# A change to a kernel

A Trainium2 kernel in raw Bass. Each change is traced through the code before it is run; then its result is given, and at the end why.

## The kernel

This version passes the check below. Parts that the changes do not touch are left out, as marked.

~~~python
from contextlib import ExitStack
import concourse.bass as bass
from concourse import mybir
P = 128
CH = 4
SRC = CH
NB = 8
REL = 16
PARTS = 3
LN_EPS = 1e-5
SKIP = 1 << 20
SLOTS = 4
PAIR = 2
# ... lines 14 to 21 left out
def need(eng, sem, count):
    if isinstance(count, int) and count <= 0:
        return
    eng.wait_ge(sem, count)
class Chain:
    def __init__(self, eng, sem):
        self.eng, self.sem, self.count, self.base = eng, sem, 0, 0
    def mark(self, ins):
        ins.then_inc(self.sem, 1)
        self.count += 1
        return self.count
    def need(self, at):
        self.eng.wait_ge(self.sem, self.base + at)
    def link(self, ins):
        self.need(self.mark(ins))
def run_steps(eng, plan, step, chain=None, marks=()):
    marks = list(marks)
    for first, last, looped in plan:
        if not looped:
            for s in range(first, last + 1):
                step(0, s)
            continue
        assert first % SLOTS == 0 and (last - first + 1) % SLOTS == 0
        loops = (last - first + 1) // SLOTS
        with eng.Fori(0, loops) as i:
            if chain:
                before, base, per_pass = chain.count, chain.base, marks.pop(0)
                chain.base = i * per_pass + base
            for c in range(first, first + SLOTS):
                step(i, c)
        if chain:
            assert chain.count - before == per_pass, ("marks in a pass", chain.count - before)
            chain.base = base + (loops - 1) * per_pass
def gnn_kernel(nc, x, src_cols, dst_cols, dst_next_cols, dst_rows, dst_prev_rows, type_line,
               weight_cols, pool_w, pool_b, ln_pool_g, ln_pool_b, final_w, final_b, ln_final_g, ln_final_b,
               coeff_raw, weight, comp, bias, out):
    N, D = x.shape
    TILES = src_cols.shape[1]
    EP = TILES * P
    ROWS = CH * P
    DENSE = -(-N // ROWS)
    TAIL = (N - (DENSE - 1) * ROWS) // CH
    EDGE = -(-TILES // CH)
    GROUPS = DENSE + EDGE
    LAST_TILES = TILES - (EDGE - 1) * CH
    PAIRS = TILES // PAIR
    assert DENSE == TILES and D == P and (N - (DENSE - 1) * ROWS) % CH == 0 and TILES % PAIR == 0
    LAST_A = GROUPS + 6
    LOOP_A = 2 * SLOTS
    LOOP_A_END = LOOP_A + (DENSE - 2 - LOOP_A) // SLOTS * SLOTS
    LOOP_E = -(-(DENSE + 7) // SLOTS) * SLOTS
    LOOP_E_END = LOOP_E + (GROUPS - 1 - LOOP_E) // SLOTS * SLOTS
    PLAN_A = [(0, LOOP_A - 1, False), (LOOP_A, LOOP_A_END - 1, True), (LOOP_A_END, LOOP_E - 1, False),
# ... lines 75 to 80 left out
    mask_line = nc.dram_tensor("mask_line", [1, TILES * P], U8).ap()
    x_dst_table = nc.dram_tensor("x_dst_table", [P, TILES * D], F32).ap()
    with ExitStack() as ctx:
        def sb(name, shape, dt=F32):
            return ctx.enter_context(nc.sbuf_tensor(name, shape, dt))
        def sem(name):
            return ctx.enter_context(nc.semaphore(name))
# ... lines 88 to 99 stand in the diff
        comp_rest = sb("comp_rest", [PARTS * REL, 2, NB])
        comp_rep = sb("comp_rep", [PARTS * REL, NB, P], BF16)
        part_mask = sb("part_mask", [P, 2, PARTS])
        rel_id = sb("rel_id", [PARTS * REL, 1])
        one = sb("one", [P, 1])
        soft = sb("soft", [P, 6])
        src_i = sb("src_i", [P, TILES], I32)
# ... lines 107 to 112 left out
        e_weight = sb("e_weight", [P, TILES])
        inv_deg = sb("inv_deg", [P, TILES])
        same_prev = sb("same_prev", [P, EP], U8)
        onehot = sb("onehot", [PARTS * REL, EP], BF16)
        d_cur = sb("d_cur", [TILES, P], I32)
        d_prev = sb("d_prev", [TILES, P], I32)
        carry = sb("carry", [1, 3, P])
        carry_col = sb("carry_col", [TILES, 1])
        same_rows = sb("same_rows", [TILES, P], U8)
        rows = sb("rows", [P, SLOTS, CH + 1, D])
        x_dst = sb("x_dst", [P, SLOTS, D])
        xT = sb("xT", [P, 2, CH + 1, D])
        hp = sb("hp", [P, D])
        pooled = sb("pooled", [P, 2, D])
        work = sb("work", [P, 8 * CH, D])
        agg_now = sb("agg_now", [P, 2, CH, D])
        outb = sb("outb", [P, 2, CH, D])
        junk = sb("junk", [P, 2, CH, D], BF16)
        bn = sb("bn", [P, 2 * CH + 1, 6])
        st = sb("st", [P, 8, 3 * CH + 1])
        ysq = sb("ysq", [P, 2, CH])
        agg_all = sb("agg_all", [P, EDGE * CH, D])
        y_root = sb("y_root", [P, EDGE * CH * D])
        w_raw = y_root[:, 0:12 * D].rearrange("p (w d) -> p w d", w=12)
        zero = hp
        x1 = work[:, 0:2 * CH, :].rearrange("p (b c) d -> p b c d", b=2)
        x1T = work[:, 2 * CH:4 * CH, :].rearrange("p (b c) d -> p b c d", b=2)
# ... lines 140 to 145 stand in the diff
        y_rows = agg_now[:, 1, :, :].rearrange("p (b t) d -> p b t d", b=2)
        ps = ctx.enter_context(nc.psum_tensor("ps", [P, 8, 512], F32))
# ... lines 148 to 160 stand in the diff
        S = {n: sem(n) for n in names}
        def sems(name, n):
            return [sem(f"{name}{j}") for j in range(n)]
        rows_in, dst_in, src_in = sems("rows_in", SLOTS), sems("dst_in", SLOTS), sems("src_in", SLOTS)
        dst_stored = sems("dst_stored", SLOTS)
        x1_stored, x1_scattered, out_stored = sems("x1_stored", 2), sems("x1_scattered", 2), sems("out_stored", 2)
        x1_in, out_scattered = sems("x1_in", SLOTS), sems("out_scattered", SLOTS)
        full = (DENSE - 1) * ROWS
# ... lines 169 to 175 stand in the diff
        RES, ROOT = CH + 1, 2 * CH + 1
        def cols(a, b):
            return slice(a * D, b * D)
        def is_group(c, k):
            return 0 <= c - k < GROUPS
        def is_dense(c, k):
            return 0 <= c - k < DENSE
        def is_tile(c, k):
            return 0 <= c - k < TILES
# ... lines 185 to 189 left out
        def _(sp):
            def load(i, c):
                g, slot = SLOTS * i + c, c % SLOTS
                flat = rows[:, slot, 0:CH, :].rearrange("p c d -> p (c d)")
                if c == DENSE - 1:
                    into, of = flat[0:TAIL], x_tail
                elif c < DENSE:
                    into, of = flat, x_groups[g]
                elif c == GROUPS - 1:
                    into, of = flat[:, 0:LAST_TILES * D], x_dst_table[:, (g - DENSE) * CH * D:TILES * D]
# ... lines 200 to 211 stand in the diff
            sp.dma_start(same_prev[:, :], mask_line.broadcast_to([P, EP])).then_inc(S["masks_in"], 16)
            sp.dma_start(w_raw[:, W_BASE:W_BASE + NB, :], weight[0:NB].rearrange("b k n -> k b n")) \
                .then_inc(S["bases_in"], 16)
            def step(i, c):
                s = SLOTS * i + c
                b = c % 2
                if is_tile(c, 0):
                    slot = c % SLOTS
                    sp.wait_ge(dst_in[slot], 16 * since(i, c + SLOTS, slot, SLOTS))
                    sp.dma_start(x_dst_table[:, bass.ds(s * D, D)], x_dst[:, slot, :]).then_inc(dst_stored[slot], 16)
                if c + 1 in (DENSE, DENSE + 2):
                    for j in range(SLOTS):
                        sp.wait_ge(dst_stored[j], 16 * (len(range(j, TILES, SLOTS)) - (c + 1 == DENSE)))
                if is_group(c, -1):
                    need(sp, S["dve_v"], s - 2)
                    load(i, c + 1)
                if c == LOOP_E_END:
                    sp.wait_ge(S["act_a"], c)
                    sp.dma_start(types[0:PARTS * REL, 0:EARLY], type_line[:, 0:EARLY].broadcast_to([PARTS * REL, EARLY])) \
                        .then_inc(S["types_in"], 16)
                if c == GROUPS:
                    sp.wait_ge(S["act_a"], GROUPS)
                    sp.dma_start(types[0:PARTS * REL, EARLY:EP], type_line[:, EARLY:EP].broadcast_to([PARTS * REL, EP - EARLY])) \
                        .then_inc(S["types_in"], 16)
                if is_dense(c, 4):
                    sp.wait_ge(S["act_x"], s - 3)
                    b_ = x1[:, b, :, :].rearrange("p c d -> p (c d)")
                    tail = c - 4 == DENSE - 1
                    sp.dma_start(x1_tail if tail else x1_groups[s - 4], b_[0:TAIL] if tail else b_) \
                        .then_inc(x1_stored[b], 16)
                if is_dense(c, 7):
                    sp.wait_ge(S["act_o"], s - 6)
                    b_ = outb[:, b, :, :].rearrange("p c d -> p (c d)")
                    tail = c - 7 == DENSE - 1
                    sp.dma_start(out_tail if tail else out_groups[s - 7], b_[0:TAIL] if tail else b_) \
                        .then_inc(out_stored[b], 16)
            run_steps(sp, PLAN_A, step)
        @block.gpsimd
        def _(pool):
            pool.memset(zero[:, :], 0.0).then_inc(S["const_ready"], 1)
            pool.memset(one[:, :], 1.0).then_inc(S["const_ready"], 1)
            pool.memset(ones3[:, :], 1.0).then_inc(S["const_ready"], 1)
# ... lines 254 to 260 left out
            pool.wait_ge(S["index_in"], 16 * 2)
# ... lines 262 to 271 left out
                t, slot = SLOTS * i + c, c % SLOTS
                fetch((idx[:, slot, 0:1], src_i[:, bass.ds(t, 1)]), (idx[:, slot, 1:2], dst_i[:, bass.ds(t, 1)]))
                pool.wait_ge(S["idx_ready"], 2 * t + 2)
                indirect(rows[:, slot, SRC, :], None, x[:, :], by(slot, 0)).then_inc(src_in[slot], 16)
                indirect(x_dst[:, slot, :], None, x[:, :], by(slot, 1)).then_inc(dst_in[slot], 16)
            gather(0, 0)
            gather(0, 1)
# ... lines 279 to 284 stand in the diff
                    pool.tensor_tensor(q, q, vec_raw[:, BET_P, :], ALU.add).then_inc(S["pool_p"], 1)
                if is_dense(c, 1):
                    pool.wait_ge(S["dve_t"], s)
                    h = hn[:, (c - 1) % SLOTS, :, :]
                    pool.tensor_tensor(h, h, vec_raw[:, BET_F:BET_F + 1, :].broadcast_to([P, CH, D]),
                                       ALU.add).then_inc(S["pool_b"], 1)
                if is_tile(c, -2):
                    slot = (c + 2) % SLOTS
                    need(pool, S["pe_a"], s - 1)
# ... lines 294 to 296 left out
                if is_group(c, 4) and not is_dense(c, 4):
                    n = LAST_TILES if c - 4 == GROUPS - 1 else CH
                    if c - 4 == DENSE:
                        pool.wait_ge(S["scat_ready"], 1)
                        for j in range(2):
                            pool.wait_ge(x1_stored[j], 16 * (DENSE // 2))
                    slot, d = c % SLOTS, s - 4 - DENSE
# ... lines 304 to 306 left out
                    for m in range(n):
                        indirect(x1_table[:, :], by(slot, m), x1[:, b, m, :], None).then_inc(x1_scattered[b], 16)
            run_steps(pool, PLAN_A, step)
            n_even = len([g for g in range(EDGE) if (g + DENSE + 4) % 2 == 0])
            for b, n in ((0, n_even), (1, EDGE - n_even)):
                short = (GROUPS + 3) % 2 == b
                pool.wait_ge(x1_scattered[b], 16 * (n * CH - (CH - LAST_TILES) * short))
            for j in range(2):
                pool.wait_ge(out_stored[j], 16 * (DENSE // 2))
# ... lines 316 to 326 left out
            def step_c(i, c):
# ... lines 328 to 343 left out
                if out_:
                    for n in range(PAIR):
                        indirect(out[:, :], by(slot, PAIR + n), outb[:, c % 2, PAIR * (c // 2 % 2) + n, :], None) \
                            .then_inc(out_scattered[slot], 16)
            run_steps(pool, PLAN_C, step_c)
            for j in range(SLOTS):
                pool.wait_ge(out_scattered[j], 16 * PAIR * len(range(j, PAIRS, SLOTS)))
        @block.tensor
        def _(pe):
            pe.wait_ge(S["ident_ready"], 1)
            pe.wait_ge(S["const_ready"], N_CONST)
            pe.wait_ge(S["setup_dve"], 1)
# ... lines 356 to 374 stand in the diff
                    pe.transpose(PT, pooled[:, 1 - b, :], ident[:, :]).then_inc(S["pe_cp"], 1)
# ... lines 376 to 381 stand in the diff
                    pe.wait_ge(S["act_x"], s - 4)
                    need(pe, S["act_c"], s - 5)
                    for m in range(CH):
                        last = pe.transpose(VT[:, cols(m, m + 1)], x1[:, 1 - b, m, :], ident[:, :])
                    last.then_inc(S["pe_c"], 1)
                if is_group(c, 0):
                    need(pe, S["act_a"], s)
                    pe.wait_ge(rows_in[slot], 16 * since(i, c + SLOTS, slot, SLOTS))
                    if is_tile(c, 0):
                        pe.wait_ge(src_in[slot], 16 * since(i, c + SLOTS, slot, SLOTS))
                    for m in range(CH + 1 if is_tile(c, 0) else CH):
                        last = pe.transpose(XT[:, cols(m, m + 1)], rows[:, slot, m, :], ident[:, :])
                    last.then_inc(S["pe_a"], 1)
                if is_group(c, 6):
                    pe.wait_ge(S["act_c"], s - 5)
                    need(pe, S["act_o"], s - 7)
                    pe.matmul(Y[b], ones3[:, :], bias3[:, 1, :], start=True, stop=False, skip_group_check=True)
                    for m in range(CH):
                        last = pe.matmul(Y[b][:, cols(m, m + 1)], x1T[:, 1 - b, m, :], w_cen[:, W_ROOT, :],
                                         start=False, stop=True, skip_group_check=True)
                    last.then_inc(S["pe_d"], 1)
                if c in degree_products:
                    degree_products[c]()
            def ends():
                pe.wait_ge(S["deg_dve"], 1)
                pe.matmul(GT[0:1, 0:TILES], seg[:, 1, P - 1:P], ident[0:TILES, 0:TILES], start=True, stop=True)
                pe.matmul(GT[0:1, P:P + TILES], seg[:, 2, P - 1:P], ident[0:TILES, 0:TILES], start=True, stop=True) \
                    .then_inc(S["deg_pe"], 1)
            def carries():
                pe.wait_ge(S["deg_dve"], 2)
                pe.matmul(GT[0:TILES, 0:1], carry[0:1, 2, 0:TILES], one[0:1, 0:1], start=True, stop=True) \
                    .then_inc(S["deg_pe"], 1)
            def to_columns():
                pe.wait_ge(S["deg_dve"], 3)
                pe.transpose(GT[:, 0:TILES], seg[:, 4, :], ident[0:TILES, 0:TILES]).then_inc(S["deg_pe"], 1)
            degree_products = {0: ends, 1: carries, 2: to_columns}
            run_steps(pe, PLAN_A, step)
            pe.wait_ge(S["act_o"], GROUPS)
            pe.wait_ge(S["dve_scan"], TILES)
            pe.wait_ge(S["dve_t"], GROUPS)
            pe.wait_ge(S["onehot"], 2)
            def step_c(i, c):
                s = SLOTS * i + c
                slot, b = c % SLOTS, c % 2
                if 0 <= c - 2 < PAIRS:
                    pe.wait_ge(S["dve_prod"], PAIR * (s - 1))
                    need(pe, S["dve_sum"], s - 4)
                    for m in range(NB):
                        last = pe.matmul(MT[b][:, 0:PAIR * D], w_cen[:, W_BASE + m, :],
                                         prod[:, b, m, :, :].rearrange("p t d -> p (t d)"),
                                         start=(m == 0), stop=(m == NB - 1))
                    last.then_inc(S["pe_m"], 1)
                if c < PAIRS:
                    need(pe, S["act_g"], s)
                    pe.wait_ge(x1_in[slot], 16 * PAIR * since(i, c + SLOTS, slot, SLOTS))
                    for n in range(PAIR):
                        last = pe.transpose(GT[:, cols(n, n + 1)], rows[:, slot, n, :], ident[:, :])
                    last.then_inc(S["pe_g"], 1)
                def coefficients(n):
                    if c < PAIRS:
                        need(pe, S["dve_prod"], PAIR * (s - 1) + n + 1)
                        for m in range(NB):
                            last = pe.matmul(CB[n][:, cols(m, m + 1)], comp_rep[:, m, :],
                                             onehot[:, bass.ds((s * PAIR + n) * P, P)], start=True, stop=True,
                                             skip_group_check=True)
                        last.then_inc(S["pe_cb"], 1)
                coefficients(0)
                if 0 <= c - 3 < PAIRS:
                    pe.wait_ge(S["dve_sum"], s - 2)
                    need(pe, S["dve_y"], s - 3)
                    for n in range(PAIR):
                        last = pe.transpose(ST[:, cols(n, n + 1)], sums[:, 1 - b, n, :], ident[:, :])
                    last.then_inc(S["pe_s"], 1)
                coefficients(1)
            run_steps(pe, PLAN_C, step_c)
        @block.scalar
# ... lines 458 to 467 stand in the diff
            act.wait_ge(S["soft_dve"], 1)
            nc.scalar.activation(soft[:, 2:3], soft[:, 1:2], ACT.Exp, scale=-1.0).then_inc(S["soft_act"], 1)
            act.wait_ge(S["soft_act"], 1)
            nc.scalar.activation(soft[:, 3:4], soft[:, 2:3], ACT.Ln, bias=1.0).then_inc(S["soft_act"], 1)
            def step(i, c):
                s = SLOTS * i + c
                b = c % 2
                if is_group(c, 5):
                    act.wait_ge(S["pe_c"], s - 4)
                    need(act, S["pe_d"], s - 6)
                    nc.scalar.copy(x1T[:, b, :, :].rearrange("p c d -> p (c d)"), VT).then_inc(S["act_c"], 1)
# ... lines 479 to 486 stand in the diff
                        nc.scalar.copy(agg_now[:, b, :, :], agg_all[:, bass.ds((s - DENSE) * CH, CH), :])
                    nc.scalar.copy(xT[:, b, 0:n, :].rearrange("p c d -> p (c d)"), XT[:, cols(0, n)]) \
                        .then_inc(S["act_a"], 1)
                if 1 <= c <= GROUPS + 3:
                    act.wait_ge(S["dve_q"], s)
                    if is_group(c, 8):
                        act.wait_ge(S["act_o"], s - 7)
                    nc.scalar.activation(st[:, 7, :], st[:, 6, :], ACT.Sqrt).then_inc(S["act_q"], 1)
                if is_group(c, 4):
                    act.wait_ge(S["dve_m"], s - 3)
                    need(act, S["pe_c"], s - 5)
                    if is_dense(c, 6):
                        act.wait_ge(x1_stored[b], 16 * since(i, c, 4 + b, 2))
                    elif is_group(c, 6):
                        act.wait_ge(x1_scattered[b], 16 * CH * since(i, c, DENSE + 4 + (b + DENSE + 4) % 2, 2))
                    for m in range(CH):
                        last = nc.scalar.activation(x1[:, b, m, :], hn[:, (c - 4) % SLOTS, m, :], ACT.Identity,
                                                    bias=st[:, 3, m:m + 1], scale=st[:, 7, RES + m:RES + m + 1])
                    last.then_inc(S["act_x"], 1)
                if is_dense(c, 6):
                    act.wait_ge(S["pe_d"], s - 5)
                    need(act, S["dve_q"], s - 1)
                    for m in range(CH):
                        last = nc.scalar.activation(junk[:, b, m, :], Y[b][:, cols(m, m + 1)], ACT.Square,
                                                    accum_out=ysq[:, b, m:m + 1])
                    last.then_inc(S["act_y"], 1)
                if is_dense(c, 7):
                    act.wait_ge(S["act_q"], s)
                    if c >= 9:
                        act.wait_ge(out_stored[b], 16 * since(i, c, 8 - b, 2))
                    for m in range(CH):
                        last = nc.scalar.activation(outb[:, b, m, :], Y[1 - b][:, cols(m, m + 1)], ACT.Copy,
                                                    scale=st[:, 7, ROOT + m:ROOT + m + 1])
                    last.then_inc(S["act_o"], 1)
                elif is_group(c, 7):
                    act.wait_ge(S["pe_d"], s - 6)
                    nc.scalar.copy(y_root[:, bass.ds((s - 7 - DENSE) * CH * D, CH * D)], Y[1 - b]) \
                        .then_inc(S["act_o"], 1)
            run_steps(act, PLAN_A, step)
            def step_c(i, c):
                s = SLOTS * i + c
                b = c % 2
                if c < PAIRS:
                    act.wait_ge(S["pe_g"], s + 1)
                    need(act, S["dve_prod"], PAIR * (s - 1))
                    nc.scalar.copy(xT[:, b, 0:PAIR, :].rearrange("p c d -> p (c d)"), GT[:, 0:PAIR * D]) \
                        .then_inc(S["act_g"], 1)
                if 0 <= c - 4 < PAIRS:
                    act.wait_ge(S["dve_r"], s - 3)
                    need(act, S["act_out"], s - 4)
                    nc.scalar.activation(st[:, 7, 0:PAIR], st[:, 6, 0:PAIR], ACT.Sqrt).then_inc(S["act_r"], 1)
# ... lines 538 to 540 left out
                    for n in range(PAIR):
                        last = nc.scalar.activation(outb[:, b, PAIR * (c // 2 % 2) + n, :], y_rows[:, b, n, :],
                                                    ACT.Copy, scale=st[:, 7, n:n + 1])
                    last.then_inc(S["act_out"], 1)
            run_steps(act, PLAN_C, step_c)
        @block.vector
        def _(dve):
            own = Chain(dve, S["dve_own"])
# ... lines 549 to 562 stand in the diff
                own.link(dve.tensor_scalar(mean, mean, 1.0 / D, None, ALU.mult))
                own.mark(dve.tensor_tensor(to, of, mean.unsqueeze(2).broadcast_to([P, n, D]), ALU.subtract))
            dve.wait_ge(S["const_ready"], N_CONST)
            for k in range(PARTS):
                own.mark(dve.tensor_scalar(part_mask[:, 0, k:k + 1], part_id[:, :], float(k), None, ALU.is_equal))
            own.mark(dve.tensor_scalar(part_mask[:, 1, 0:1], part_id[:, :], float(REL), None, ALU.is_lt))
            own.mark(dve.tensor_scalar(part_mask[:, 1, 2:3], part_id[:, :], float(2 * REL), None, ALU.is_ge))
            own.link(dve.tensor_scalar(part_mask[:, 1, 1:2], part_id[:, :], float(REL), None, ALU.is_ge))
            own.mark(dve.tensor_tensor(part_mask[:, 1, 1:2], part_mask[:, 1, 1:2], part_mask[:, 1, 2:3],
                                       ALU.subtract))
            def split3(value, parts, rem, masks, n):
                own.link(dve.tensor_copy(parts[0], value))
                own.link(dve.tensor_tensor(rem[0], value, parts[0], ALU.subtract))
                own.link(dve.tensor_copy(parts[1], rem[0]))
                own.link(dve.tensor_tensor(rem[1], rem[0], parts[1], ALU.subtract))
                own.link(dve.tensor_copy(parts[2], rem[1]))
                own.link(dve.tensor_scalar(rem[0], parts[0], masks[0:n, 0:1], None, ALU.mult))
# ... lines 580 to 599 stand in the diff
            K3 = PARTS * REL
            def tile_ends():
                dve.wait_ge(S["deg_pe"], 1)
                own.mark(dve.tensor_scalar(carry[:, 0, 0:TILES], GT[0:1, 0:TILES], 1.0, None, ALU.add))
                own.link(dve.tensor_copy(carry[:, 1, 0:TILES], GT[0:1, P:P + TILES]))
                dve.tensor_tensor_scan(carry[:, 2, 1:TILES], carry[:, 1, 0:TILES - 1], carry[:, 0, 0:TILES - 1], 0.0,
                                       ALU.mult, ALU.add).then_inc(S["deg_dve"], 1)
            def inverse_degrees():
                dve.wait_ge(S["deg_pe"], 2)
                own.link(dve.tensor_copy(carry_col[:, :], GT[0:TILES, 0:1]))
                own.link(dve.scalar_tensor_tensor(pos, run, carry_col[:, 0:1], pos, ALU.mult, ALU.add))
                own.link(dve.tensor_scalar(deg, pos, 1.0, None, ALU.add))
                dve.reciprocal(seg[:, 4, :], deg).then_inc(S["deg_dve"], 1)
            def degree_columns():
                dve.wait_ge(S["deg_pe"], 3)
                dve.tensor_copy(inv_deg[:, :], GT[:, 0:TILES]).then_inc(S["deg_dve"], 1)
                dve.wait_ge(S["index_in"], 16 * 2)
                dve.wait_ge(S["edges_in"], 16 * (1 + PARTS))
                own.link(dve.tensor_tensor(same_next[:, :], dst_i[:, :], dst_n[:, :], ALU.is_equal))
                dve.scalar_tensor_tensor(scat_i[:, :], same_next[:, :], float(SKIP), dst_i[:, :],
                                         ALU.mult, ALU.add).then_inc(S["scat_ready"], 1)
# ... lines 621 to 626 stand in the diff
                own.link(dve.tensor_scalar(rel_id[:, :], part_mask[0:K3, 1, 1:2], -float(REL), part_id[0:K3, :],
                                           ALU.mult, ALU.add))
                own.link(dve.scalar_tensor_tensor(rel_id[:, :], part_mask[0:K3, 1, 2:3], -float(2 * REL),
                                                  rel_id[:, :], ALU.mult, ALU.add))
            def one_hot(a, z, loads):
# ... lines 632 to 639 stand in the diff
                own.mark(dve.scalar_tensor_tensor(st[:, 1, a:b], m2e, D * LN_EPS, m2o, ALU.add, ALU.add))
                return at
            def spread(a, b):
                return own.mark(dve.scalar_tensor_tensor(st[:, 2, a:b], st[:, 0, a:b], 0.25, st[:, 0, a:b],
                                                         ALU.mult, ALU.mult))
# ... lines 645 to 657 stand in the diff
                                                              vec_cen[:, 2, :], ALU.mult, ALU.add))
                if is_tile(c, 2):
                    if c == 2:
                        dve.wait_ge(S["masks_in"], 16)
                    dve.wait_ge(S["pe_cp"], s - 1)
                    need(dve, S["dve_scan"], s - 2)
                    first = 0.0 if c == 2 else agg_line[:, bass.ds((s - 2) * P - 1, 1)]
                    dve.tensor_tensor_scan(agg_line[:, bass.ds((s - 2) * P, P)], same_prev[:, bass.ds((s - 2) * P, P)],
                                           PT, first, ALU.mult, ALU.max).then_inc(S["dve_scan"], 1)
                if is_tile(c, 1):
                    own.need(hp_at)
                    own.mark(dve.bn_stats(bn[:, SRC, :], hp[:, :]))
                def residual_stats(a, z):
                    if is_group(c, 3):
                        if a == 0:
                            own.need(before_residual)
                            dve.wait_ge(S["dve_v"], s - 2)
                        for m in range(a, z):
# ... lines 676 to 681 stand in the diff
                        own.mark(dve.tensor_tensor(st[:, 3, RES:ROOT], bn[:, RES:ROOT, 1], bn[:, RES:ROOT, 4],
                                                   ALU.add))
                    before_residual = own.count
                    own.need(at)
                    at = spread(0, ROOT)
                    if is_dense(c, 7):
                        dve.wait_ge(S["act_y"], s - 6)
                        own.mark(dve.tensor_scalar(st[:, 5, ROOT:ROOT + CH], ysq[:, 1 - b, :], 1.0 / D, LN_EPS,
                                                   ALU.mult, ALU.add))
# ... lines 691 to 695 left out
                    n = ROOT + CH if is_dense(c, 7) else ROOT
                    dve.reciprocal(st[:, 6, 0:n], st[:, 5, 0:n]).then_inc(S["dve_q"], 1)
                if is_group(c, 2) and not is_dense(c, 2):
                    h = hn[:, (c - 2) % SLOTS, :, :]
                    dve.wait_ge(S["dve_t"], s - 1)
                    beta_at = own.mark(dve.tensor_tensor(
                        h, h, vec_raw[:, BET_F:BET_F + 1, :].broadcast_to([P, CH, D]), ALU.add))
                residual_stats(2, CH)
                if is_group(c, 2):
                    if is_dense(c, 2):
                        dve.wait_ge(S["pool_b"], s - 1)
                    else:
                        own.need(beta_at)
                    h = hn[:, (c - 2) % SLOTS, :, :].rearrange("p c d -> p (c d)")
                    dve.scalar_tensor_tensor(
                        h, h, 0.0, rows[:, (c - 2) % SLOTS, 0:CH, :].rearrange("p c d -> p (c d)"),
                        ALU.max, ALU.add).then_inc(S["dve_v"], 1)
                if 1 <= c <= GROUPS + 3:
                    dve.wait_ge(S["act_q"], s)
                if is_group(c, 4):
                    dve.scalar_tensor_tensor(st[:, 3, 0:CH], st[:, 3, RES:ROOT], -0.5, st[:, 7, RES:ROOT],
                                             ALU.mult, ALU.mult).then_inc(S["dve_m"], 1)
                if is_group(c, 1):
                    if is_tile(c, 1):
                        need(dve, S["pe_cp"], s - 2)
# ... lines 721 to 727 stand in the diff
                        if m < CH - 1:
                            own.mark(last)
# ... lines 730 to 736 stand in the diff
                s = SLOTS * i + c
                b = c % 2
                last_pair = 0 <= c - 4 < PAIRS
                def product(n):
                    if 0 <= c - 1 < PAIRS:
                        dve.wait_ge(S["pe_cb"], PAIR * (s - 1) + n + 1)
                        if n == 0:
                            dve.wait_ge(S["act_g"], s)
                            need(dve, S["pe_m"], s - 3)
                        dve.tensor_tensor(prod[:, 1 - b, :, n, :], CB[n].rearrange("p (m d) -> p m d", m=NB),
                                          xT[:, 1 - b, n:n + 1, :].broadcast_to([P, NB, D]), ALU.mult) \
                           .then_inc(S["dve_prod"], 1)
                if last_pair:
                    dve.wait_ge(S["pe_s"], s - 3)
                    need(dve, S["act_out"], s - 5)
                    for n in range(PAIR):
                        t = (s - 4) * PAIR + n
                        last = dve.scalar_tensor_tensor(y_rows[:, b, n, :], ST[:, cols(n, n + 1)],
                                                        inv_deg[:, bass.ds(t, 1)], y_root[:, bass.ds(t * D, D)],
                                                        ALU.mult, ALU.add)
                    last.then_inc(S["dve_y"], 1)
                    dve.wait_ge(S["dve_y"], s - 3)
                    for n in range(PAIR):
                        at = own.mark(dve.bn_stats(bn[:, n, :], y_rows[:, b, n, :]))
# ... lines 761 to 764 left out
                if 0 <= c - 3 < PAIRS:
# ... lines 766 to 769 left out
                    dve.tensor_tensor_scan(sums[:, 1 - b, :, :].rearrange("p t d -> p (t d)"),
                                           same_prev[:, bass.ds((s - 3) * PAIR * P, PAIR * P)],
                                           MT[1 - b][:, 0:PAIR * D], first, ALU.mult, ALU.add) \
# ... lines 773 to 777 left out
                if last_pair:
# ... lines 779 to 781 left out
                    dve.reciprocal(st[:, 6, 0:PAIR], st[:, 5, 0:PAIR]).then_inc(S["dve_r"], 1)
            run_steps(dve, PLAN_C, step_c, own, (SLOTS * 6,))
def kernel(x, src, dst, edge_type_16, edge_weight, L0_gnn_pool_w, L0_gnn_pool_b, L0_gnn_ln_pool_g,
# ... lines 785 to 790 left out
    N, E = x.shape[0], src.shape[0]
# ... lines 792 to 797 left out
    arrays = {
# ... lines 799 to 805 left out
        "weight_cols": by_tile(line(edge_weight, 0)),
        "pool_w": L0_gnn_pool_w, "pool_b": L0_gnn_pool_b, "ln_pool_g": L0_gnn_ln_pool_g,
        "ln_pool_b": L0_gnn_ln_pool_b, "final_w": L0_gnn_final_w, "final_b": L0_gnn_final_b,
        "ln_final_g": L0_gnn_ln_final_g, "ln_final_b": L0_gnn_ln_final_b, "coeff_raw": L0_gnn_coeff_raw,
        "weight": L1_gnn_weight, "comp": L1_gnn_comp, "bias": L1_gnn_bias,
# ... lines 811 to 822 left out
~~~

## The check

Each version is built for the chip and then run in the instruction-level simulator with its race detector on. The run must end, and the outputs must be finite and agree with the reference within bounds. A version can fail by a data race, a semaphore race, a deadlock, NaN or inf, wrong values, a read of memory that it has not written, or a refusal by the build. The simulator fills memory that was never written with NaN and refuses most reads of bytes that still belong to an earlier tile.

## Change 1, to the kernel above

~~~diff
--- before.py
+++ after.py
@@ -88,12 +88,10 @@
         ident = sb("ident", [P, P])
         part_id = sb("part_id", [P, 1])
         row_mean = sb("row_mean", [P, 16])
-        w_cen = sb("w_cen", [P, 12, D])
+        w_cen = sb("w_cen", [P, 13, D])
         vec_raw = sb("vec_raw", [P, 7, D])
         vec_cen = sb("vec_cen", [P, 3, D])
-        split = sb("split", [PARTS, PARTS, 2 * D], BF16)
-        rest = sb("rest", [PARTS, 2, 2 * D])
-        bias3 = sb("bias3", [PARTS, 2, CH * D], BF16)
+        bias3 = sb("bias3", [PARTS, 3, CH * D], BF16)
         ones3 = sb("ones3", [PARTS, P], BF16)
         comp_raw = sb("comp_raw", [PARTS * REL, NB])
         comp_split = sb("comp_split", [PARTS * REL, PARTS, NB], BF16)
@@ -140,6 +138,8 @@
         hn = work[:, 4 * CH:8 * CH, :].rearrange("p (b c) d -> p b c d", b=4)
         agg_line = agg_all[:, :, :].rearrange("p t d -> p (t d)")
         types = agg_line.bitcast(I32)
+        biases, rest = outb[0:PARTS, 0, 0:3, :], outb[0:PARTS, 1, :, :]
+        split = x1[0:PARTS, :, :, :].rearrange("p b c d -> p (b c d)").bitcast(BF16)
         seg = agg_now[0:TILES, :, :, :].rearrange("p b c d -> p (b c) d")
         prod = work[:, :, :].rearrange("p (b m t) d -> p b m t d", b=2, m=NB)
         sums = agg_now[:, 0, :, :].rearrange("p (b t) d -> p b t d", b=2)
@@ -148,13 +148,14 @@
         def banks(a, n):
             return ps[:, a:a + n, :].rearrange("p b n -> p (b n)")
         XT, H = banks(0, 2), [banks(2, 1), banks(3, 1)]
+        HD, HG = H
         VT, HE, PT = banks(4, 1), ps[:, 5, 0:D], ps[:, 5, D:2 * D]
         Y = [banks(6, 1), banks(7, 1)]
         CB = [banks(0, 2), banks(2, 2)]
         GT, MT, ST = banks(4, 1), [banks(5, 1), banks(6, 1)], banks(7, 1)
-        names = ("weights_in", "bases_in", "rows_of_dst_in", "index_in", "edges_in", "mask_made", "mask_stored",
+        names = ("weights_in", "soft_in", "vectors_in", "bases_in", "rows_of_dst_in", "index_in", "edges_in", "mask_made", "mask_stored",
                  "masks_in", "types_in", "onehot", "const_ready", "ident_ready", "scat_ready",
-                 "setup_dve", "bases_dve", "soft_dve", "soft_act", "pe_a", "act_a", "pe_b", "pe_e", "dve_q", "act_q", "dve_m",
+                 "setup_dve", "bases_dve", "soft_dve", "soft_act", "pe_a", "act_a", "pe_b", "pe_bg", "pe_e", "dve_h", "dve_q", "act_q", "dve_m",
                  "dve_t", "dve_te", "pool_b", "pool_p", "dve_v", "act_x", "pe_c", "pe_cp", "act_c", "dve_scan", "pe_d",
                  "act_y", "act_o", "dve_own", "idx_ready", "deg_dve", "deg_pe", "c_own", "pe_g", "act_g",
                  "pe_cb", "dve_prod", "pe_m", "dve_y", "dve_sum", "pe_s", "dve_r", "act_r", "act_out")
@@ -169,7 +170,7 @@
         x_groups, x1_groups, out_groups = (
             t[0:full, :].rearrange("(g p c) d -> g p (c d)", p=P, c=CH) for t in (x, x1_table, out))
         x_tail, x1_tail, out_tail = (t[full:N, :].rearrange("(p c) d -> p (c d)", c=CH) for t in (x, x1_table, out))
-        W_TOP, W_BOT, W_POOL, W_ROOT, W_BASE = 0, 1, 2, 3, 4
+        W_TOP, W_BOT, W_POOL, W_ROOT, W_BASE, W_GAM = 0, 1, 2, 3, 4, 12
         GAM_F, BET_F, GAM_P, BET_P = 3, 4, 5, 6
         N_CONST = 6
         EARLY = (LOOP_E_END - DENSE) * CH * P
@@ -200,12 +201,13 @@
                 else:
                     into, of = flat, x_dst_table[:, bass.ds((g - DENSE) * CH * D, CH * D)]
                 sp.dma_start(into, of).then_inc(rows_in[slot], 16)
+            for w, ap in ((W_TOP, final_w[0:D, :]), (W_POOL, pool_w)):
+                sp.dma_start(w_raw[:, w, :], ap).then_inc(S["weights_in"], 16)
+            load(0, 0)
+            for w, ap in ((W_BOT, final_w[D:2 * D, :]), (W_ROOT, weight[NB])):
+                sp.dma_start(w_raw[:, w, :], ap).then_inc(S["weights_in"], 16)
             for tile, ap in ((d_cur, dst_rows), (d_prev, dst_prev_rows)):
                 sp.dma_start(tile[:, :], ap).then_inc(S["rows_of_dst_in"], 16)
-            load(0, 0)
-            for w, ap in ((W_TOP, final_w[0:D, :]), (W_BOT, final_w[D:2 * D, :]), (W_POOL, pool_w)):
-                sp.dma_start(w_raw[:, w, :], ap).then_inc(S["weights_in"], 16)
-            sp.dma_start(w_raw[:, W_ROOT, :], weight[NB]).then_inc(S["weights_in"], 16)
             sp.wait_ge(S["mask_made"], 1)
             sp.dma_start(mask_line.rearrange("o (t e) -> (o t) e", e=P), same_rows[:, :]).then_inc(S["mask_stored"], 16)
             sp.wait_ge(S["mask_stored"], 16)
@@ -279,6 +281,8 @@
             def step(i, c):
                 s = SLOTS * i + c
                 b = c % 2
+                if c == 1:
+                    pool.wait_ge(S["vectors_in"], 16 * 3)
                 if is_tile(c, 1):
                     pool.wait_ge(S["dve_te"], s)
                     q = pooled[:, b, :]
@@ -356,19 +360,25 @@
             def step(i, c):
                 s = SLOTS * i + c
                 slot, b = c % SLOTS, c % 2
-                if is_group(c, 1):
-                    pe.wait_ge(S["act_a"], s)
-                    need(pe, S["dve_t"], s - 2)
-                    edge = not is_dense(c, 1)
-                    pe.matmul(H[1 - b], ones3[:, :], bias3[:, 0, :], start=True, stop=False,
+                def dense_products(bank, bias_row, w, edge):
+                    pe.matmul(bank, ones3[:, :], bias3[:, bias_row, :], start=True, stop=False,
                               skip_group_check=True)
                     for m in range(CH):
-                        last = pe.matmul(H[1 - b][:, cols(m, m + 1)], xT[:, 1 - b, m, :], w_cen[:, W_TOP, :],
+                        last = pe.matmul(bank[:, cols(m, m + 1)], xT[:, 1 - b, m, :], w_cen[:, w, :],
                                          start=False, stop=not edge, skip_group_check=True)
                         if edge:
-                            last = pe.matmul(H[1 - b][:, cols(m, m + 1)], agg_now[:, 1 - b, m, :],
+                            last = pe.matmul(bank[:, cols(m, m + 1)], agg_now[:, 1 - b, m, :],
                                              w_cen[:, W_BOT, :], start=False, stop=True, skip_group_check=True)
-                    last.then_inc(S["pe_b"], 1)
+                    return last
+                if is_dense(c, 1):
+                    pe.wait_ge(S["act_a"], s)
+                    need(pe, S["dve_h"], s - 1)
+                    dense_products(HD, 0, W_TOP, False).then_inc(S["pe_b"], 1)
+                elif is_group(c, 1):
+                    pe.wait_ge(S["act_a"], s)
+                    pe.wait_ge(S["dve_h"], DENSE)
+                    pe.wait_ge(S["dve_t"], s - 2)
+                    dense_products(H[1 - b], 0, W_TOP, True).then_inc(S["pe_b"], 1)
                 if is_tile(c, 2):
                     pe.wait_ge(S["pool_p"], s - 1)
                     need(pe, S["dve_scan"], s - 2)
@@ -376,6 +386,9 @@
                 if is_tile(c, 1):
                     pe.matmul(HE, xT[:, 1 - b, SRC, :], w_cen[:, W_POOL, :],
                               start=True, stop=True).then_inc(S["pe_e"], 1)
+                if is_dense(c, 1):
+                    need(pe, S["dve_t"], s - 1)
+                    dense_products(HG, 2, W_GAM, False).then_inc(S["pe_bg"], 1)
                 if c == 5:
                     pe.wait_ge(S["deg_dve"], 4)
                 if is_group(c, 5):
@@ -458,10 +471,13 @@
         def _(act):
             for tile, ap in ((src_i, src_cols), (dst_i, dst_cols)):
                 act.dma_start(tile[:, :], ap).then_inc(S["index_in"], 16)
-            for v, ap in enumerate((final_b, bias, pool_b, ln_final_g, ln_final_b, ln_pool_g, ln_pool_b)):
-                act.dma_start(vec_raw[:, v, :], ap.broadcast_to([P, D])).then_inc(S["weights_in"], 16)
-            act.dma_start(soft[:, 0:1], coeff_raw.broadcast_to([P, 1])).then_inc(S["weights_in"], 16)
-            act.dma_start(e_weight[:, :], weight_cols).then_inc(S["weights_in"], 16)
+            vectors = (final_b, bias, pool_b, ln_final_g, ln_final_b, ln_pool_g, ln_pool_b)
+            for v in (0, 1, 2, GAM_F):
+                act.dma_start(vec_raw[:, v, :], vectors[v].broadcast_to([P, D])).then_inc(S["weights_in"], 16)
+            act.dma_start(soft[:, 0:1], coeff_raw.broadcast_to([P, 1])).then_inc(S["soft_in"], 16)
+            act.dma_start(e_weight[:, :], weight_cols).then_inc(S["soft_in"], 16)
+            for v in (GAM_P, BET_P, BET_F):
+                act.dma_start(vec_raw[:, v, :], vectors[v].broadcast_to([P, D])).then_inc(S["vectors_in"], 16)
             act.dma_start(dst_n[:, :], dst_next_cols).then_inc(S["edges_in"], 16)
             for k in range(PARTS):
                 act.dma_start(comp_raw[k * REL:(k + 1) * REL, :], comp).then_inc(S["edges_in"], 16)
@@ -479,8 +495,8 @@
                 if is_group(c, 0):
                     act.wait_ge(S["pe_a"], s + 1)
                     need(act, S["pe_b"], s - 1)
-                    if is_tile(c, 2):
-                        act.wait_ge(S["pe_e"], s - 1)
+                    if is_dense(c, 2):
+                        act.wait_ge(S["pe_bg"], s - 1)
                     n = CH + 1 if is_tile(c, 0) else CH
                     if not is_dense(c, 0):
                         act.wait_ge(S["dve_scan"], TILES - 2 if c < DENSE + 2 else TILES)
@@ -549,14 +565,6 @@
             own.mark(dve.memset(bn[:, :, :], 0.0))
             own.mark(dve.memset(ysq[:, :, :], 0.0))
             own.mark(dve.memset(st[:, :, :], 0.0))
-            same, pos, run, deg = (seg[:, k, :] for k in (0, 1, 2, 3))
-            dve.wait_ge(S["rows_of_dst_in"], 16 * 2)
-            dve.tensor_tensor(same_rows[:, :], d_cur[:, :], d_prev[:, :], ALU.is_equal).then_inc(S["mask_made"], 1)
-            own.link(dve.tensor_tensor(same, d_cur[:, :], d_prev[:, :], ALU.is_equal))
-            own.mark(dve.tensor_tensor_scan(run, same, same, 1.0, ALU.mult, ALU.min))
-            own.link(dve.tensor_copy(deg, same))
-            own.link(dve.memset(deg[:, 0:1], 0.0))
-            dve.tensor_tensor_scan(pos, deg, deg, 0.0, ALU.mult, ALU.add).then_inc(S["deg_dve"], 1)
             def centre(to, of, mean):
                 n = to.shape[1]
                 own.link(dve.tensor_reduce(mean, of, AX_X, ALU.add))
@@ -580,20 +588,31 @@
                 for k in range(1, PARTS):
                     own.link(dve.scalar_tensor_tensor(rem[0], parts[k], masks[0:n, k:k + 1], rem[0],
                                                       ALU.mult, ALU.add))
-            dve.wait_ge(S["weights_in"], 16 * 13)
-            own.link(dve.tensor_scalar(soft[:, 4:5], soft[:, 0:1], -1.0, None, ALU.mult))
-            dve.tensor_tensor(soft[:, 1:2], soft[:, 0:1], soft[:, 4:5], ALU.max).then_inc(S["soft_dve"], 1)
+            dve.wait_ge(S["weights_in"], 16 * 8)
             dve.wait_ge(S["ident_ready"], 1)
             own.mark(dve.tensor_tensor(w_raw[:, W_ROOT, :], w_raw[:, W_ROOT, :], ident[:, :], ALU.add))
             centre(vec_cen[:, :, :], vec_raw[:, 0:3, :], row_mean[:, 12:15])
             centre(w_cen[:, 0:W_BASE, :], w_raw[:, 0:W_BASE, :], row_mean[:, 0:W_BASE])
-            both = vec_cen[0:PARTS, 0:2, :].rearrange("p v d -> p (v d)")
-            split3(both, [split[:, k, :] for k in range(PARTS)], [rest[:, k, :] for k in range(2)],
-                   part_mask[:, 0, :], PARTS)
-            for v in range(2):
+            own.link(dve.tensor_copy(biases[:, 0:2, :], vec_cen[0:PARTS, 0:2, :]))
+            own.mark(dve.tensor_tensor(biases[:, 2, :], vec_cen[0:PARTS, 0, :], vec_raw[0:PARTS, GAM_F, :], ALU.mult))
+            own.link(dve.tensor_tensor(w_cen[:, W_GAM, :], w_cen[:, W_TOP, :], vec_raw[:, GAM_F, :], ALU.mult))
+            parts = [split[:, k * 3 * D:(k + 1) * 3 * D].rearrange("p (v d) -> p v d", v=3) for k in range(PARTS)]
+            split3(biases, parts, [rest[:, 0:3, :], work[0:PARTS, 12:15, :]], part_mask[:, 0, :], PARTS)
+            for v in range(3):
                 last = dve.tensor_copy(bias3[:, v, :].rearrange("p (c d) -> p c d", c=CH),
-                                       rest[:, 0:1, cols(v, v + 1)].broadcast_to([PARTS, CH, D]))
-                own.mark(last) if v == 0 else last.then_inc(S["setup_dve"], 1)
+                                       rest[:, v:v + 1, :].broadcast_to([PARTS, CH, D]))
+                own.mark(last) if v < 2 else last.then_inc(S["setup_dve"], 1)
+            dve.wait_ge(S["soft_in"], 16 * 2)
+            own.link(dve.tensor_scalar(soft[:, 4:5], soft[:, 0:1], -1.0, None, ALU.mult))
+            dve.tensor_tensor(soft[:, 1:2], soft[:, 0:1], soft[:, 4:5], ALU.max).then_inc(S["soft_dve"], 1)
+            same, pos, run, deg = (seg[:, k, :] for k in (0, 1, 2, 3))
+            dve.wait_ge(S["rows_of_dst_in"], 16 * 2)
+            dve.tensor_tensor(same_rows[:, :], d_cur[:, :], d_prev[:, :], ALU.is_equal).then_inc(S["mask_made"], 1)
+            own.link(dve.tensor_tensor(same, d_cur[:, :], d_prev[:, :], ALU.is_equal))
+            own.mark(dve.tensor_tensor_scan(run, same, same, 1.0, ALU.mult, ALU.min))
+            own.link(dve.tensor_copy(deg, same))
+            own.link(dve.memset(deg[:, 0:1], 0.0))
+            dve.tensor_tensor_scan(pos, deg, deg, 0.0, ALU.mult, ALU.add).then_inc(S["deg_dve"], 1)
             dve.wait_ge(S["soft_act"], 2)
             own.link(dve.tensor_scalar(soft[:, 5:6], soft[:, 0:1], 0.0, soft[:, 3:4], ALU.max, ALU.add))
             own.link(dve.tensor_scalar(e_scale[:, :], e_weight[:, :], soft[:, 5:6], 1.0, ALU.mult, ALU.add))
@@ -621,6 +640,7 @@
             def bases():
                 dve.wait_ge(S["bases_in"], 16)
                 centre(w_cen[:, W_BASE:W_BASE + NB, :], w_raw[:, W_BASE:W_BASE + NB, :], row_mean[:, 4:4 + NB])
+            def basis_coefficients():
                 split3(comp_raw[:, :], [comp_split[:, k, :] for k in range(PARTS)],
                        [comp_rest[:, k, :] for k in range(2)], part_mask[:, 1, :], K3)
                 own.link(dve.tensor_copy(comp_rep[:, :, :], comp_rest[:, 0, :].unsqueeze(2).broadcast_to([K3, NB, P])))
@@ -632,8 +652,8 @@
                 dve.wait_ge(S["types_in"], 16 * loads)
                 dve.tensor_scalar(onehot[:, a:z], types[0:K3, a:z], rel_id[:, 0:1], None,
                                   ALU.is_equal).then_inc(S["onehot"], 1)
-            beside = {0: tile_ends, 1: inverse_degrees, 2: degree_columns, 3: bases,
-                      GROUPS + 2: lambda: one_hot(0, EARLY, 1)}
+            beside = {0: tile_ends, 1: inverse_degrees, 2: degree_columns, 3: basis_coefficients,
+                      GROUPS + 3: lambda: one_hot(0, EARLY, 1)}
             def moments(a, b):
                 me, m2e, mo, m2o = (bn[:, a:b, k] for k in (1, 2, 4, 5))
                 at = own.mark(dve.tensor_tensor(st[:, 0, a:b], me, mo, ALU.subtract))
@@ -645,13 +665,17 @@
             def variance(a, b):
                 return own.mark(dve.scalar_tensor_tensor(st[:, 5, a:b], st[:, 1, a:b], 1.0 / D, st[:, 2, a:b],
                                                          ALU.mult, ALU.add))
+            bases()
+            dve.wait_ge(S["vectors_in"], 16 * 3)
             def step(i, c):
                 s = SLOTS * i + c
                 b = c % 2
                 if is_group(c, 1):
                     dve.wait_ge(S["pe_b"], s)
+                    bank = HD if is_dense(c, 1) else H[1 - b]
                     for m in range(CH):
-                        own.mark(dve.bn_stats(bn[:, m, :], H[1 - b][:, cols(m, m + 1)]))
+                        last = own.mark(dve.bn_stats(bn[:, m, :], bank[:, cols(m, m + 1)])) if m < CH - 1 \
+                            else dve.bn_stats(bn[:, m, :], bank[:, cols(m, m + 1)]).then_inc(S["dve_h"], 1)
                 if is_tile(c, 1):
                     dve.wait_ge(S["pe_e"], s)
                     hp_at = own.mark(dve.scalar_tensor_tensor(hp[:, :], HE, e_scale[:, bass.ds(s - 1, 1)],
@@ -676,6 +700,8 @@
                             own.mark(dve.bn_stats(bn[:, RES + m, :], hn[:, (c - 3) % SLOTS, m, :]))
                 if 1 <= c <= GROUPS + 3:
                     own.need(own.count)
+                    if is_group(c, 1):
+                        dve.wait_ge(S["dve_h"], s)
                     at = moments(0, ROOT)
                     if is_group(c, 4):
                         need(dve, S["dve_m"], s - 4)
@@ -721,7 +747,12 @@
                         dve.scalar_tensor_tensor(pooled[:, b, :], hp[:, :], st[:, 7, SRC:SRC + 1],
                                                  vec_raw[:, GAM_P, :], ALU.mult, ALU.mult).then_inc(S["dve_te"], 1)
                     need(dve, S["act_x"], s - 4)
-                    for m in range(CH):
+                    if is_dense(c, 1):
+                        dve.wait_ge(S["pe_bg"], s)
+                        last = dve.tensor_tensor(
+                            hn[:, (c - 1) % SLOTS, :, :], HG.rearrange("p (c d) -> p c d", c=CH),
+                            st[:, 7, 0:CH].unsqueeze(2).broadcast_to([P, CH, D]), ALU.mult)
+                    for m in range(0 if is_dense(c, 1) else CH):
                         last = dve.scalar_tensor_tensor(hn[:, (c - 1) % SLOTS, m, :], H[1 - b][:, cols(m, m + 1)],
                                                         st[:, 7, m:m + 1], vec_raw[:, GAM_F, :],
                                                         ALU.mult, ALU.mult)
@@ -730,7 +761,7 @@
                     last.then_inc(S["dve_t"], 1)
                 if c in beside:
                     beside[c]()
-            run_steps(dve, PLAN_A, step, own, (SLOTS * 19, SLOTS * 17))
+            run_steps(dve, PLAN_A, step, own, (SLOTS * 15, SLOTS * 16))
             one_hot(EARLY, EP, 2)
             own = Chain(dve, S["c_own"])
             def step_c(i, c):
~~~

### Trace

1. Hunks in order.
 - SBUF: `w_cen` grows 12→13 rows; `split` and `rest` are dropped as tensors; `bias3` has 3 rows.
 - Aliases: `biases`, `rest` on `outb`; `split` on `x1` as BF16.
 - PSUM and names: `HD` is bank 2, `HG` bank 3; new semaphores `soft_in`, `vectors_in`, `pe_bg`, `dve_h`; `W_GAM` = 12.
 - SP: setup DMAs are reordered.
 - Pool: a `vectors_in` wait at c == 1.
 - PE: `dense_products`, run twice per dense group (HD, HG), once per edge group.
 - ACT: the DMAs of the vectors, `coeff_raw` and `weight_cols` are split over three semaphores; the xT guard becomes `pe_bg`.
 - DVE setup: the degree block moves down, `W_GAM` and the third bias row are built, soft moves.
 - DVE steps: `bases()` runs before the loop, `one_hot` moves to GROUPS + 3, the last `bn_stats` increments `dve_h`, dense hn is one `tensor_tensor` from `HG`, mark counts become 15 and 16.

2. Space. `w_cen` adds 512 B and `bias3` 1024 B; `split` frees 1536 B and `rest` 2048 B. The total falls.

3. Load counts. SP increments `weights_in` for W_TOP, W_POOL, W_BOT, W_ROOT (4), ACT for vectors 0, 1, 2, GAM_F (4): 16 * 8 matches. `soft_in` has two DMAs and a wait of 16 * 2; `vectors_in` has three and 16 * 3. All are full totals, so early partial increments of another DMA cannot satisfy them. GAM_P is read by DVE only after `dve.wait_ge(S["vectors_in"], 16 * 3)`; GAM_F is covered by `weights_in`; Pool reads BET_P and BET_F from c = 1, after its new wait. No printed wait on the old 13 remains. Some Pool setup lines are left out, and nothing is concluded from them.

4. Setup data. `centre(w_cen...)` ends in a mark, and the next `own.link(dve.tensor_copy(biases...))` waits for it. So W_TOP is complete before the `W_GAM` product. `biases[:, 2, :]` is marked and the following link covers it before `split3`. All three rows of `biases` are therefore written. Parts are 3 * 128 = 384 BF16 each, 1152 in total, inside the 2048 BF16 of x1's 8 * 128 fp32. The second remainder is `work[0:PARTS, 12:15, :]`, beyond x1's rows 0–7 and below hn's 16–31. `rest` holds four rows on `outb` buffer 1, separate from `biases` on buffer 0. Each operand starts at partition 0, so the differing-quadrant hang does not arise. After `split3`, rem[0] is the masked sum, and `rest[:, v:v + 1, :]` selects row v. The last copy raises `setup_dve`; PE waits for it.

5. Do later writers reach these aliases too soon? ACT first writes x1 at c = 4 after `dve_m`, x1T at c = 5, outb at c = 7 after `act_q`, itself after `dve_q`. All follow DVE setup. Closed. The BF16 `bitcast` changes element width on a contiguous row; the printed code has only an I32 bitcast of fp32 for comparison. That leaves a small residual build risk with no contrary line.

6. Can the setup order deadlock? SP waits `mask_made` before loading the bases. DVE needs only weights, soft and destination rows before `mask_made`, and SP issues those before its wait. `bases()` comes afterwards. ACT waits `soft_dve`, and DVE sets it before waiting `soft_act`. PE's `ends` waits for `deg_dve` 1, set in setup; DVE's `tile_ends` then waits for `deg_pe` 1. No cycle.

7. HD. At c = 1 PE skips the zero wait and writes bank 2. DVE waits `pe_b` ≥ 1, runs four `bn_stats`, and the last makes `dve_h` 1. At c = 2 PE waits `dve_h` ≥ 1. At s = 10, inside the loop, it waits for 9. VectorE is strict FIFO, so the last increment covers the earlier three reads. The missing own mark: does `moments(0, ROOT)` read bn row 3 too early? `dve.wait_ge(S["dve_h"], s)` stands directly before it, while `own.need(own.count)` covers the others.

8. HG. PE waits `dve_t` ≥ s - 1 before rewriting bank 3; DVE waits `pe_bg` ≥ s before reading it. At s = 10 PE needs `dve_t` 9, from DVE step 9. That DVE step needs `pe_b`, `pe_e`, `pe_bg` 9 from PE step 9, and `act_q` 9 from ACT step 9. ACT step 9 needs `pe_a` 10, issued in PE step 9. Nothing from the latter part of PE step 10 is needed. At step 1 `pe_bg` precedes `carries`, and `dve_t` precedes `inverse_degrees`. Closed.

9. The dense-to-edge change is suspicious: which bank does c = DENSE + 1 take, with only `dve_t` ≥ DENSE - 1? TILES is even by the assert and DENSE equals TILES, so c is odd, b = 1, and `H[1 - b]` is bank 2. `dve_h` ≥ DENSE proves its last dense reader finished. At DENSE + 2 the bank is 3 and `dve_t` ≥ DENSE covers the last HG read. At DENSE + 3 bank 2 is reused with `dve_t` ≥ DENSE + 1, covering the first edge group. Odd DENSE would fail, but the assert excludes it.

10. xT. ACT at step s overwrites group s - 2, which PE reads in step s - 1 for HD, HE and HG. `pe_bg` ≥ s - 1 is raised by the HG product, last of the three, and the Trainium skill (TensorE: Matmul & The Clock Gate) states that MATMULs complete in program order. The removed `pe_e` wait is thus covered. `is_dense(c, 2)` extends through c = DENSE + 1, the last case needed; thereafter `pe_b` suffices.

11. Bank 5. HE at step s + 1 follows PE's waits on `pool_p` ≥ s and `dve_scan` ≥ s - 1. DVE's scan in step s + 1 still awaits the new PT. HE at that step is issued straight after the transpose, and DVE waits `pe_e` for that step before its scan, so it does not read PT while HE is being written.

12. Values. HG = x(W_TOP·γ) + b·γ, with W and b centred before γ. The columns scale per output feature, and multiplying by `st[:, 7, 0:CH]` equals the former (H·rstd)·γ up to rounding. Statistics still come from HD without γ. The `tensor_tensor` has one PSUM input, an SBUF broadcast and an SBUF output, which is legal. `act_q` ≥ s precedes its st read; `act_x` ≥ s - 4 protects the hn slot.

13. Marks. Each dense step loses one `bn_stats` mark and three multiply marks: 19 - 4 = 15. Each edge step loses one: 17 - 1 = 16. Both agree with the assertion in `run_steps`. `last` is set by the `tensor_tensor` when the m loop is empty.

14. Moved helpers. `basis_coefficients` at c = 3 follows the `edges_in` wait at c = 2. `one_hot(0, EARLY, 1)` at GROUPS + 3 still precedes the final `one_hot`. Does its `types_in` ≥ 16 meet the second types DMA? SP can issue that DMA at c == GROUPS after `act_a` GROUPS, which could already occur before the former GROUPS + 2 call. The move changes when DVE waits, not when SP issues the two DMAs. The DMA page of the Trainium skill warns that two in-flight DMAs may mix their counts. SP issues the first load after `act_a` ≥ LOOP_E_END, several steps earlier, so it has probably landed. This remains the residual race risk.

15. The forecast is a pass. The riskiest new access is the first edge write over HD/HG; it is closed by `pe.wait_ge(S["dve_h"], DENSE)` with even DENSE. The shared `types_in` threshold and the widening bitcast are lesser, undecided risks.

Verdict before the run: it passes the check (chance of passing: 82 in 100).

### Result

The version passed the check.

## Why change 1 passed

A near version failed with a data race:

~~~text
RaceCondition: Single-core race (core 0)
READ(w_cen) without proper synchronization with prior op WRITE(w_cen) which is DVE instruction #17, but this READ is only synchronized with DVE instructions through #16.
Prior Instruction I-4197 : DVE TensorTensor wait:S[dve_own]>=16 out=[dt.float32@w_cen_set:[[1664, 128], [1, 512]]] in=[dt.float32@y_root_set:[[12800, 128], [1, 512]], dt.float32@row_mean_set:[[16, 128], [1, 4], [0, 128]]] op=AluOpType.subtract  update:S[dve_own]++1
[cut]
~~~

From that version to this one:

~~~diff
--- before.py
+++ after.py
@@ -594,5 +594,5 @@
             centre(vec_cen[:, :, :], vec_raw[:, 0:3, :], row_mean[:, 12:15])
             centre(w_cen[:, 0:W_BASE, :], w_raw[:, 0:W_BASE, :], row_mean[:, 0:W_BASE])
-            own.mark(dve.tensor_copy(biases[:, 0:2, :], vec_cen[0:PARTS, 0:2, :]))
+            own.link(dve.tensor_copy(biases[:, 0:2, :], vec_cen[0:PARTS, 0:2, :]))
             own.mark(dve.tensor_tensor(biases[:, 2, :], vec_cen[0:PARTS, 0, :], vec_raw[0:PARTS, GAM_F, :], ALU.mult))
             own.link(dve.tensor_tensor(w_cen[:, W_GAM, :], w_cen[:, W_TOP, :], vec_raw[:, GAM_F, :], ALU.mult))
~~~

The most fragile place is the DVE setup that builds the new weight row. `centre(w_cen[:, 0:W_BASE, :], ...)` ends with an `own.mark` on the subtraction that writes W_TOP. `mark` only increments `dve_own`; it waits for nothing. The W_GAM product then reads `w_cen[:, W_TOP, :]`. Between them, `own.link(dve.tensor_copy(biases[:, 0:2, :], ...))` marks the copy and waits for the whole count so far, which includes the subtraction.

The near version had `own.mark` on that copy, and the two instructions after it come before any further wait. Its message names the subtraction writing `w_cen_set`, which waits for `S[dve_own]>=16` and is DVE instruction #17. The read was synchronized only through #16. The message does not print the reading instruction; it is likely the W_GAM product, the first reader of W_TOP after the subtraction.

The rule is that a DVE instruction reading what an earlier DVE instruction wrote needs a semaphore wait that covers that write, or an explicit drain, between the two. It comes from the message, and the Trainium skill's VectorE page agrees: DRAIN does not make a same-engine read-after-write safe. That the near version reads stale weights on a chip is not run.

The trace in hindsight. The forecast was right. Step 4 decided it: it names the `own.link` on the `biases` copy as what completes W_TOP.

Step 6, "DVE needs only weights, soft and destination rows", is false: DVE also waits for `const_ready` and `ident_ready` before `mask_made`. The same step's "SP issues those before its wait" is false in part: ACT issues both `soft_in` DMAs and the four vector DMAs of `weights_in`, and SP issues only the other four `weights_in` DMAs and the destination rows.

Step 14, "several steps earlier", is false as a general count: by the formula for `LOOP_E_END`, `GROUPS - LOOP_E_END` is between 1 and 4, and TILES is not printed. Its "probably landed" is a guess.

Step 15, "widening bitcast", is false: F32 to BF16 narrows the element from 4 bytes to 2.

The pass settles that the bitcast builds and that the checker accepts the shared `types_in` threshold. Whether that threshold is safe on a chip is not run.

To carry over. When a derived operand is added to a DVE setup chain, find the last mark on each input and check that a wait covering that mark stands before the new read, since engine order alone does not complete the write.
